# A change to a kernel

A Trainium2 kernel in raw Bass. Each change is traced through the code before it is run; then its result is given, and at the end why.

## The inputs

From the reference program:

~~~python
kernel_name = 'mk_adaln_ffn_d1_seqx_r2_35e75b'
~~~

The reference program's inputs, by name, type and shape:

~~~text
x: float32 [2, 2048, 512]
cond_1024: float32 [2, 512]
L0_cond_Wq: float32 [512, 512]
L0_cond_bq: float32 [512]
L0_cond_Wk: float32 [512, 512]
L0_cond_bk: float32 [512]
L0_cond_Wv: float32 [512, 512]
L0_cond_bv: float32 [512]
L0_cond_Wo: float32 [512, 512]
L0_cond_bo: float32 [512]
L0_ffn_wqkv: float32 [2, 512, 1536]
L0_ffn_q_scale: float32 [2, 64]
L0_ffn_k_scale: float32 [2, 64]
L0_ffn_wo: float32 [2, 512, 512]
L0_ffn_ln_g: float32 [2, 512]
L0_ffn_ln_b: float32 [2, 512]
L0_ffn_w1: float32 [2, 512, 2730]
L0_ffn_b1: float32 [2, 2730]
L0_ffn_w2: float32 [2, 1365, 512]
L0_ffn_b2: float32 [2, 512]
~~~

## The kernel

This version passes the check below. Parts that the changes do not touch are left out, as marked.

~~~python
from contextlib import ExitStack
import numpy as np
import concourse.bass as bass
from concourse import mybir
F32 = mybir.dt.float32
F32R = mybir.dt.float32r
I32 = mybir.dt.int32
ALU = mybir.AluOpType
ACT = mybir.ActivationFunctionType
AX_X = mybir.AxisListType.X
P = 128
QUAD = 4
RSQRT_SEED = float(0x5F3759DF)
MASKED = -1.0e37
START = 1
def rope_tables(n, dim, window):
    half = np.arange(0, dim, 2, dtype=np.float32)
# ... lines 18 to 34 left out
def adaln_ffn_program(nc, x, cond, wqT, bq, wk, bk, wvT, bv, woT, bo,
                      wqkv, q_scale, k_scale, wo, ln_g, ln_b, w1, b1, w2, b2, out):
    B, N, D = x.shape
    L, _, QKV = wqkv.shape
    HD = q_scale.shape[1]
    INNER = QKV // 3
    H = INNER // HD
    HID = w2.shape[1]
    CH = 16
    CHD = D // CH
    KT_ = D // P
    PAIRS = INNER // P
    TB = N // P
    TILES = B * TB
    BLOCKS = TILES // QUAD
    BPB = TB // QUAD
    HM = -(-HID // P)
    ROWS = [min(P, HID - m * P) for m in range(HM)]
    WIN = 3
    SLOTS = QUAD + WIN - 1
# ... lines 55 to 61 stand in the diff
    rope_dram = nc.inline_tensor(np.ascontiguousarray(rope).reshape(P, TB * 4 * HD), "rope_const").ap()
    mask_dram = nc.inline_tensor(band_masks().reshape(P, 3 * WIN * P), "mask_const").ap()
    head_of = (np.arange(D).reshape(KT_, P).T[:, :, None] // CHD == np.arange(CH)[None, None, :])
    headmask_dram = nc.inline_tensor(
        np.ascontiguousarray((head_of / np.sqrt(CHD)).astype(np.float32)).reshape(P, KT_ * CH), "headmask_const").ap()
    x_in = nc.dram_tensor("x_layer_in", (SROWS, D), F32).ap()
    x_mid = nc.dram_tensor("x_after_attention", (SROWS, D), F32).ap()
    x_rows = x.rearrange("b n d -> (b n) d")
    out_rows = out.rearrange("b n d -> (b n) d")
    ctx = ExitStack()
    sems = []
    def sem(name):
        sems.append(ctx.enter_context(nc.semaphore(name)))
        return sems[-1]
    def sb_in(stack):
        return lambda name, shape, dt=F32: stack.enter_context(nc.sbuf_tensor(name, shape, dt))
    def pair(sb, name, shape):
        return sb(name + "_hi", shape, F32R), sb(name + "_lo", shape, F32R)
    with ctx:
# ... lines 81 to 83 left out
        out_tiles = sb("out_tiles", [P, 2, D])
        bank = [ctx.enter_context(nc.psum_tensor(f"bank{i}", [P, 512], F32)) for i in range(2)]
        pt_banks = ctx.enter_context(nc.psum_tensor("bank23", [P, 2, 512], F32))
        bank += [pt_banks[:, 0, :], pt_banks[:, 1, :]]
        bank += [ctx.enter_context(nc.psum_tensor(f"bank{i}", [P, 512], F32)) for i in range(4, 8)]
        with ExitStack() as st:
            s = sb_in(st)
            c_wv = pair(s, "c_wv", [P, KT_, 2, CW])
            c_wo = pair(s, "c_wo", [P, KT_, D])
            c_wq = s("c_wq", [P, KT_, D])
            c_wk = s("c_wk", [P, KT_, D])
            c_wv_raw = s("c_wv_raw", [P, KT_, D])
            c_wo_raw = s("c_wo_raw", [P, KT_, D])
            c_cond = s("c_cond", [P, KT_, B])
            c_bq = s("c_bq", [P, KT_])
            c_bk = s("c_bk", [P, KT_])
            c_bk_wide = s("c_bk_wide", [P, KT_, P])
            c_headmask = s("c_headmask", [P, KT_, CH])
            c_bv = s("c_bv", [P, D])
            c_bo = s("c_bo", [P, D])
            c_qT = s("c_qT", [P, KT_, B])
            c_qblk = s("c_qblk", [P, KT_, B, CH])
            c_A = s("c_A", [P, KT_, B * CH])
            c_c = s("c_c", [P, B * CH])
            c_x = s("c_x", [P, QUAD, D])
            zero = s("zero", [P, D])
            c_xT = pair(s, "c_xT", [P, 2, KT_, P])
            c_att = s("c_att", [P, 2, CH])
            c_tmp = s("c_tmp", [P, 2, D])
            c_ctx = s("c_ctx", [P, 2, D])
            c_ctxT = pair(s, "c_ctxT", [P, 2, KT_, P])
# ... lines 115 to 145 left out
        with ExitStack() as st:
# ... lines 147 to 149 left out
            f_x = s("f_x", [P, 2, D])
            f_stage1 = s("f_stage1", [P, 2, 2, KT_, P])
            f_stage2 = s("f_stage2", [P, 2, D])
            f_b2 = s("f_b2", [P, D])
# ... lines 154 to 159 left out
            f_w2 = pair(s, "f_w2", [P, HM, D])
            f_hraw = s("f_hraw", [P, 2, QUAD * P])
            f_hT = pair(s, "f_hT", [P, 2, KT_, QUAD * P])
# ... lines 163 to 172 stand in the diff
        c_Ab_lo = sem("c_Ab_lo"); c_xT_mm = sem("c_xT_mm"); c_xT_hi = sem("c_xT_hi"); c_xT_lo = sem("c_xT_lo")
        c_v_mm = sem("c_v_mm"); c_att_add = sem("c_att_add"); c_att_set = sem("c_att_set"); c_v_biased = sem("c_v_biased")
        c_ctx_set = sem("c_ctx_set"); c_ctxT_mm = sem("c_ctxT_mm"); c_ctxT_hi = sem("c_ctxT_hi")
        c_ctxT_lo = sem("c_ctxT_lo"); c_o_mm = sem("c_o_mm"); c_o_set = sem("c_o_set")
        c_stored = [sem(f"c_stored{i}") for i in range(2)]
# ... lines 178 to 213 left out
        def row_of_tile(x):
            return x * P + x // TB
        def here(x):
            return 0 <= x < TILES
        def load_shifted(sp, src, dst, row, done):
            sp.dma_start(dst[:, 0:HALF], src[bass.ds(row + 1, P), 0:HALF]).then_inc(done, 16)
            sp.dma_start(dst[:, HALF:D], src[bass.ds(row, P), HALF:D]).then_inc(done, 16)
# ... lines 221 to 224 left out
        def stage_up(eng, l, m):
            for side in range(2):
                c0 = side * HID + m * P
# ... lines 228 to 236 left out
        assert HM == 11 and BLOCKS % 2 == 0
        def pair_of(u, what):
            return 4 + 2 * ((SLOT[what] + u * len(SLOT)) % 2)
        def waits_end(eng):
            eng.sem_inc(waits_over[eng.engine], 1)
        def three_passes(pe, dst, w, m, start, stop):
            pe.matmul(dst, w[0], m[0], start=start, stop=False)
            pe.matmul(dst, w[0], m[1], start=False, stop=False)
            return pe.matmul(dst, w[1], m[0], start=False, stop=stop)
        ctx.enter_context(nc.allow_non_contiguous_dma(reason="small vectors laid along the partitions"))
        block = ctx.enter_context(nc.Block())
# ... lines 248 to 266 stand in the diff
                        sp.dma_start(scratch[b * BROWS:b * BROWS + 1, :], zero[0:1, :]).then_inc(pads_out, 16)
# ... lines 268 to 288 stand in the diff
                    sp.wait_ge(f_stored[i], START + l * (BLOCKS * 32))
                    waits_end(sp)
                sp.wait_ge(f_hT_lo, START + l * FHTS)
                sp.wait_ge(f_hT_hi, START + l * FHTS)
                waits_end(sp)
                def load_h(x):
                    if x >= QUAD:
                        sp.wait_ge(a_hT_mm, START + l * TILES + x - QUAD + 1)
                    load_shifted(sp, x_in, a_h[:, x % QUAD, :], row_of_tile(x), a_h_in[x % QUAD])
                def load_res(x):
                    if x >= 2:
                        sp.wait_ge(a_out_set, START + l * TILES + x - 1)
                    sp.dma_start(a_res[:, x % 2, :], x_in[row_of_tile(x) + 1:row_of_tile(x) + 1 + P, :])\
                      .then_inc(a_res_in[x % 2], 16)
                def store(x):
                    sp.wait_ge(a_out_set, START + l * TILES + x + 1)
                    sp.dma_start(x_mid[row_of_tile(x) + 1:row_of_tile(x) + 1 + P, :], out_tiles[:, x % 2, :])\
                      .then_inc(a_stored[x % 2], 16)
# ... lines 307 to 356 left out
            def feed(l):
# ... lines 358 to 370 left out
                for m in range(HM):
# ... lines 372 to 379 left out
                    if m == 0:
                        for side in range(2):
                            c0 = side * HID
# ... lines 383 to 388 left out
                        sp.dma_start(f_b2[:], b2[bass.ds(l, 1), :].to_broadcast([P, D])).then_inc(f_small_in, 16)
                for blk in range(0, BLOCKS):
                    n = l * BLOCKS + blk
                    for j in range(QUAD):
                        sp.wait_ge(f_stored[j], START + n * 32)
                        sp.dma_start(f_res[:, j, :], x_mid[bass.ds(row_of(blk, j) + 1, P), :])\
                          .then_inc(f_res_in[j], 16)
                    for j in range(QUAD):
                        sp.wait_ge(f_res_step, START + 2 * (n * QUAD + j - 2 + 1) if j >= 2 else START + 2 * n * QUAD)
                        sp.dma_start(f_x[:, j % 2, :], x_rows[bass.ds((blk * QUAD + j) * P, P), :])\
                          .then_inc(f_x_in[j % 2], 16)
                    for j in range(QUAD):
                        sp.wait_ge(f_out_set, START + n * QUAD + j + 1)
# ... lines 402 to 408 stand in the diff
                feed(l)
            for i in range(QUAD):
                sp.wait_ge(f_stored[i], START + L * (BLOCKS * 32))
            sp.wait_ge(f_h_in, START + L * (BLOCKS + 1) * 32)
        @block.tensor
        def _(pe):
            def transpose_tile(dst, src):
                for k in range(KT_):
# ... lines 417 to 503 stand in the diff
                def h_T(x):
                    pe.wait_ge(a_h_in[x % QUAD], START + (l * BLOCKS + x // QUAD + 1) * 32)
# ... lines 506 to 521 left out
                def project(which, x, done):
# ... lines 523 to 525 left out
                    for k in range(KT_):
                        mm = three_passes(pe, work[:], [a_hT[i][:, x % 2, k, :] for i in range(2)],
                                          [a_w[which][i][:, k, :] for i in range(2)], k == 0, k == KT_ - 1)
                    mm.then_inc(done, 1)
# ... lines 530 to 545 left out
                def project_out(x):
# ... lines 547 to 555 left out
                    for k in range(PAIRS):
                        mm = three_passes(pe, work[:], [a_OT[i][:, k, :] for i in range(2)],
# ... lines 558 to 631 left out
            def feed(l):
                def h_T(k, dst):
                    for j in range(QUAD):
                        mm = pe.transpose(dst[:, j * P:(j + 1) * P], f_h[:, j, k * P:(k + 1) * P], ident[:])
# ... lines 636 to 639 left out
                def one_block(blk, u):
                    n = l * BLOCKS + blk
                    nh = l * FHTS + (blk + 1) * KT_
                    def up(m):
# ... lines 644 to 650 left out
                        for which, dst, done in ((0, pair_of(u, m), f_a_mm), (1, pair_of(u, m) + 1, f_g_mm)):
                            pe.wait_ge(f_w1_hi, START + l * HM + m + 1)
                            pe.wait_ge(f_w1_lo, START + l * HM + m + 1)
                            c0 = which * HID + m * P
                            for k in range(KT_):
                                mm = three_passes(pe, bank[dst][0:ROWS[m], :],
# ... lines 657 to 659 left out
                    def next_h_T(k):
                        if k == 0:
                            pe.wait_ge(f_h_normed, START + (l * (BLOCKS + 1) + blk + 2) * QUAD)
# ... lines 663 to 667 left out
                    def down(m):
# ... lines 669 to 672 left out
                        for j in range(QUAD):
                            if m == 0:
                                pe.wait_ge(f_out_set, START + n * QUAD)
                            mm = three_passes(pe, bank[j][:],
                                              [f_u[i][0:ROWS[m], m % 2, j * P:(j + 1) * P] for i in range(2)],
                                              [f_w2[i][0:ROWS[m], m, :] for i in range(2)], m == 0, m == HM - 1)
                        mm.then_inc(f_w2_mm, 1)
# ... lines 680 to 687 left out
                    down(HM - 2)
                    down(HM - 1)
# ... lines 690 to 696 stand in the diff
                feed(l)
# ... lines 698 to 740 stand in the diff
                turn, work = bank[6], bank[7]
                def square(which, x):
# ... lines 743 to 745 left out
                def q_copy(x):
                    act.wait_ge(a_q_rotated, START + G + x)
                    act.activation(a_qraw[:], work[:], ACT.Copy).then_inc(a_q_copied, 1)
                def k_copy(x):
                    act.wait_ge(a_k_rotated, START + G + x)
                    act.activation(a_kraw[:], work[:], ACT.Copy).then_inc(a_k_copied, 1)
                def h_T(x):
                    act.wait_ge(a_hT_mm, START + G + x + 1)
                    act.activation(a_hT[0][:, x % 2, :, :], quarters(turn[:]), ACT.Copy).then_inc(a_hT_hi, 1)
                def q_T(x):
                    act.wait_ge(a_QT_mm, START + G + x + 1)
                    act.activation(a_QT[0][:, x % 2, :, :], quarters(turn[:]), ACT.Copy).then_inc(a_QT_hi, 1)
                def k_T(x):
                    slot = x % QUAD + WIN - 1
                    act.wait_ge(a_KT_mm, START + G + x + 1)
                    act.activation(a_KT[0][:, :, slot * P:(slot + 1) * P], quarters(turn[:]), ACT.Copy).then_inc(a_KT_hi, 1)
                def value(x):
                    act.wait_ge(a_v_mm, START + G + x + 1)
                    act.activation(a_V[0][:, x % QUAD + WIN - 1, :], work[:], ACT.Copy).then_inc(a_V_hi, 1)
# ... lines 765 to 832 left out
            def feed(l):
# ... lines 834 to 842 left out
                for i in range(2):
                    act.wait_ge(a_stored[i], START + (l + 1) * (TILES // 2 * 16))
                for k in range(KT_):
                    act.wait_ge(f_hT_raw, START + l * FHTS + k + 1)
                    act.activation(f_hT[0][:, 0, k, :], f_hraw[:, k % 2, :], ACT.Copy).then_inc(f_hT_hi, 1)
                def one_block(blk, u):
                    n = l * BLOCKS + blk
                    act.wait_ge(f_hT_mm, START + l * FHTS + blk * KT_ + KT_)
                    load_shifted_block(act, x_mid, f_h, row_of(blk + 1, 0), f_h_in)
                    def h_T(k):
                        act.wait_ge(f_hT_raw, START + l * FHTS + (blk + 1) * KT_ + k + 1)
                        if k == 0:
                            act.wait_ge(f_g_mm, START + n * HM)
                        act.activation(f_hT[0][:, 1 - u, k, :], f_hraw[:, k % 2, :], ACT.Copy).then_inc(f_hT_hi, 1)
                    for m in range(HM):
                        act.wait_ge(f_g_mm, START + n * HM + m + 1)
                        act.wait_ge(f_u_raw, START + (n * HM + m - 1 if m >= 2 else n * HM))
                        act.activation(f_gate[0:ROWS[m], m % 2, :], bank[pair_of(u, m) + 1][0:ROWS[m], :], ACT.Gelu,
# ... lines 861 to 863 left out
                        act.activation(f_u[0][0:ROWS[m], m % 2, :], f_uraw[0:ROWS[m], m % 2, :], ACT.Copy)\
# ... lines 865 to 869 left out
                            h_T(2)
                            h_T(3)
# ... lines 872 to 878 stand in the diff
                feed(l)
        @block.vector
        def _(dve):
# ... lines 882 to 968 stand in the diff
                turn, work = bank[6], bank[7]
                def sums(which, x):
                    dve.wait_ge((a_q_squared, a_k_squared)[which], START + G + x + 1)
                    dve.wait_ge(a_norms_set, START + G + x)
                    dve.tensor_reduce(a_ss[:, which * H:(which + 1) * H], a_sq[:, which, :].rearrange("p (h d) -> p h d", d=HD),
                                      AX_X, ALU.add).then_inc(a_ss_set, 1)
                def k_norm(x):
# ... lines 976 to 978 left out
                    dve.tensor_tensor(heads, heads, a_rs[:, H:2 * H].unsqueeze(2).to_broadcast([P, H, HD]), ALU.mult)\
# ... lines 980 to 984 left out
                def q_T(x):
                    dve.wait_ge(a_QT_hi, START + G + x + 1)
                    dve.tensor_tensor(a_QT[1][:, x % 2, :, :], quarters(turn[:]), a_QT[0][:, x % 2, :, :], ALU.subtract).then_inc(a_QT_lo, 1)
                def k_T(x):
                    slot = x % QUAD + WIN - 1
                    dve.wait_ge(a_KT_hi, START + G + x + 1)
                    dve.tensor_tensor(a_KT[1][:, :, slot * P:(slot + 1) * P], quarters(turn[:]),
                                      a_KT[0][:, :, slot * P:(slot + 1) * P], ALU.subtract).then_inc(a_KT_lo, 1)
# ... lines 993 to 1075 left out
            def feed(l):
# ... lines 1077 to 1127 left out
                def one_block(blk, u):
# ... lines 1129 to 1148 left out
                    def result(j):
                        dve.wait_ge(f_w2_mm, START + (n + 1) * HM)
                        dve.wait_ge(f_res_step, START + 2 * (n * QUAD + j + 1))
                        dve.tensor_tensor(f_res[:, j, :], bank[j][:], f_res[:, j, :], ALU.add).then_inc(f_out_set, 1)
# ... lines 1153 to 1157 left out
                    for m in range(HM):
# ... lines 1159 to 1161 left out
                        if m == 3:
                            scale(l * (BLOCKS + 1) + blk + 1)
# ... lines 1164 to 1172 left out
                            residual(3)
                    for j in range(QUAD):
                        result(j)
# ... lines 1176 to 1182 stand in the diff
                feed(l)
        @block.gpsimd
        def _(pool):
            def attention(l):
                G = l * TILES
                RS = 14
                halves = lambda a: a.rearrange("p (h t d) -> p h t d", h=H, t=2)
                table = lambda x, c: a_rope[:, x % TB:x % TB + 1, c, :].rearrange("p a (t d) -> p a t d", t=2)\
                    .to_broadcast([P, H, 2, HD // 2])
# ... lines 1192 to 1245 left out
            def feed(l):
                for m in range(HM):
# ... lines 1248 to 1255 left out
                    for side in range(2):
                        lo = pool.tensor_tensor(wide(1)[:, side], raw[:, side], wide(0)[:, side], ALU.subtract)
                        if side == 0:
                            lo.then_inc(f_w1_hi, 1)
                        else:
                            lo.then_inc(f_w1_lo, 1)
# ... lines 1262 to 1264 left out
                        pool.tensor_copy(f_w2[0][0:ROWS[m], m, :], f_stage2[0:ROWS[m], m % 2, :]).then_inc(f_w2_hi, 1)
                    pool.wait_ge(f_w2_hi, START + l * HM + m + 1)
                    pool.tensor_tensor(f_w2[1][0:ROWS[m], m, :], f_stage2[0:ROWS[m], m % 2, :], f_w2[0][0:ROWS[m], m, :],
# ... lines 1268 to 1274 stand in the diff
_INS = ["x", "cond_1024", "L0_cond_Wq", "L0_cond_bq", "L0_cond_Wk", "L0_cond_bk", "L0_cond_Wv", "L0_cond_bv",
        "L0_cond_Wo", "L0_cond_bo", "L0_ffn_wqkv", "L0_ffn_q_scale", "L0_ffn_k_scale", "L0_ffn_wo", "L0_ffn_ln_g",
        "L0_ffn_ln_b", "L0_ffn_w1", "L0_ffn_b1", "L0_ffn_w2", "L0_ffn_b2"]
# ... lines 1278 to 1295 left out
~~~

## The check

Each version is built for the chip and then run in the instruction-level simulator with its race detector on. The run must end, and the outputs must be finite and agree with the reference within bounds. A version can fail by a data race, a semaphore race, a deadlock, NaN or inf, wrong values, a read of memory that it has not written, or a refusal by the build. The simulator fills memory that was never written with NaN and refuses most reads of bytes that still belong to an earlier tile.

## Change 1, to the kernel above

~~~diff
--- before.py
+++ after.py
@@ -55,7 +55,8 @@
     HALF = D // 2
     BROWS = N + 1
     SROWS = B * BROWS + QUAD * P + 1
-    CW = HALF + CH // 2
+    CA = CH // 2
+    CW = CA + HALF + CA
     assert HD * 2 == P and D == 4 * P and INNER == 4 * P and TB % QUAD == 0 and CHD * CH == D
     ident_dram = nc.inline_tensor(np.eye(P, dtype=np.float32), "identity_const").ap()
     rope = rope_tables(N, HD, 256).reshape(TB, P, 4, HD).transpose(1, 0, 2, 3)
@@ -163,10 +164,9 @@
             f_gate = s("f_gate", [P, 2, QUAD * P])
             f_uraw = s("f_uraw", [P, 2, QUAD * P])
             f_u = pair(s, "f_u", [P, 2, QUAD * P])
-        started = ctx.enter_context(nc.semaphore("started"))
         waits_over = {eng.engine: sem(f"waits_over{i}") for i, eng in enumerate((nc.sync, nc.tensor, nc.vector, nc.gpsimd))}
         ident_in = sem("ident_in"); zero_set = sem("zero_set"); pads_out = sem("pads_out")
-        c_small_in = sem("c_small_in"); c_wq_in = sem("c_wq_in"); c_wk_in = sem("c_wk_in")
+        c_q_in = sem("c_q_in"); c_bk_in = sem("c_bk_in"); c_bias_in = sem("c_bias_in"); c_wq_in = sem("c_wq_in"); c_wk_in = sem("c_wk_in")
         c_wv_in = sem("c_wv_in"); c_wo_in = sem("c_wo_in"); c_x_in = [sem(f"c_x_in{i}") for i in range(QUAD)]
         c_bk_set = sem("c_bk_set"); c_q_mm = sem("c_q_mm"); c_q_set = sem("c_q_set"); c_A_mm = sem("c_A_mm")
         c_A_set = sem("c_A_set"); c_wvo_hi = sem("c_wvo_hi"); c_wvo_lo = sem("c_wvo_lo"); c_Ab_hi = sem("c_Ab_hi")
@@ -248,19 +248,23 @@
         @block.sync
         def _(sp):
             def condition():
+                def store(t):
+                    sp.wait_ge(c_o_set, START + t + 1)
+                    sp.dma_start(x_in[row_of_tile(t) + 1:row_of_tile(t) + 1 + P, :], out_tiles[:, t % 2, :])\
+                      .then_inc(c_stored[t % 2], 16)
+                for k in range(KT_):
+                    sp.dma_start(c_wq[:, k, :], wqT[k * P:(k + 1) * P, :]).then_inc(c_wq_in, 16)
+                    if k == 0:
+                        sp.dma_start(c_cond[:], cond).then_inc(c_q_in, 16)
                 sp.dma_start(ident[:], ident_dram).then_inc(ident_in, 16)
-                for r in range(QUAD):
+                sp.dma_start(c_x[:, 0, :], x_rows[0:P, :]).then_inc(c_x_in[0], 16)
+                sp.dma_start(c_bq[:], bq.rearrange("(k p) -> p k", p=P)).then_inc(c_q_in, 16)
+                sp.dma_start(c_headmask[:], headmask_dram.rearrange("p (k h) -> p k h", k=KT_)).then_inc(c_q_in, 16)
+                sp.dma_start(c_wv_raw[:], wvT.rearrange("(k p) n -> p k n", p=P)).then_inc(c_wv_in, 16)
+                for r in range(1, QUAD):
                     sp.dma_start(c_x[:, r, :], x_rows[r * P:(r + 1) * P, :]).then_inc(c_x_in[r], 16)
-                sp.dma_start(c_wq[:], wqT.rearrange("(k p) n -> p k n", p=P)).then_inc(c_wq_in, 16)
-                sp.dma_start(c_cond[:], cond).then_inc(c_small_in, 16)
-                sp.dma_start(c_bq[:], bq.rearrange("(k p) -> p k", p=P)).then_inc(c_small_in, 16)
-                sp.dma_start(c_bk[:], bk.rearrange("(k p) -> p k", p=P)).then_inc(c_small_in, 16)
-                sp.dma_start(c_headmask[:], headmask_dram.rearrange("p (k h) -> p k h", k=KT_)).then_inc(c_small_in, 16)
-                sp.dma_start(c_wk[:], wk.rearrange("(k p) n -> p k n", p=P)).then_inc(c_wk_in, 16)
-                sp.dma_start(c_wv_raw[:], wvT.rearrange("(k p) n -> p k n", p=P)).then_inc(c_wv_in, 16)
-                sp.dma_start(c_bv[:], bv.unsqueeze(0).to_broadcast([P, D])).then_inc(c_small_in, 16)
-                sp.dma_start(c_bo[:], bo.unsqueeze(0).to_broadcast([P, D])).then_inc(c_small_in, 16)
-                sp.dma_start(c_wo_raw[:], woT.rearrange("(k p) n -> p k n", p=P)).then_inc(c_wo_in, 16)
+                sp.dma_start(c_bv[:], bv.unsqueeze(0).to_broadcast([P, D])).then_inc(c_bias_in, 16)
+                sp.dma_start(c_bo[:], bo.unsqueeze(0).to_broadcast([P, D])).then_inc(c_bias_in, 16)
                 sp.wait_ge(zero_set, START + 1)
                 for scratch in (x_in, x_mid):
                     for b in range(B):
@@ -268,21 +272,17 @@
                     for r in range(QUAD):
                         sp.dma_start(scratch[B * BROWS + r * P:B * BROWS + (r + 1) * P, :], zero[:]).then_inc(pads_out, 16)
                     sp.dma_start(scratch[SROWS - 1:SROWS, :], zero[0:1, :]).then_inc(pads_out, 16)
-                for b in range(B):
-                    for blk in range(0, BPB):
-                        tile0 = (b * BPB + blk) * QUAD
-                        for j in range(QUAD):
-                            sp.wait_ge(c_o_set, START + tile0 + j + 1)
-                            sp.dma_start(x_in[bass.ds(b * BROWS + 1 + (blk * QUAD + j) * P, P), :],
-                                         out_tiles[:, j % 2, :]).then_inc(c_stored[j % 2], 16)
-                            nxt = (b * BPB + blk + 1) if b + 1 < B else (b * BPB) + (blk + 1) % BPB
-                            sp.wait_ge(c_xT_mm, START + tile0 + j + 1)
-                            sp.dma_start(c_x[:, j, :], x_rows[bass.ds((nxt * QUAD + j) * P, P), :])\
-                              .then_inc(c_x_in[j], 16)
+                for t in range(TILES):
+                    if t + QUAD < TILES:
+                        sp.wait_ge(c_xT_mm, START + t + 1)
+                        sp.dma_start(c_x[:, t % QUAD, :], x_rows[(t + QUAD) * P:(t + QUAD + 1) * P, :])\
+                          .then_inc(c_x_in[t % QUAD], 16)
+                    if t >= 2:
+                        store(t - 2)
+                store(TILES - 2)
+                store(TILES - 1)
                 for i in range(2):
                     sp.wait_ge(c_stored[i], START + TILES // 2 * 16)
-                for j in range(QUAD):
-                    sp.wait_ge(c_x_in[j], START + (BLOCKS + 1) * 16)
                 sp.wait_ge(pads_out, START + 16 * 2 * (B + QUAD + 1))
             def attention(l):
                 for i in range(QUAD):
@@ -402,7 +402,6 @@
                         sp.dma_start(x_in[bass.ds(row_of(blk, j) + 1, P), :], f_res[:, j, :]).then_inc(f_stored[j], 16)
                         sp.dma_start(out_rows[bass.ds((blk * QUAD + j) * P, P), :], f_res[:, j, :])\
                           .then_inc(f_stored[j], 16)
-            sp.wait_ge(started, 1)
             condition()
             for l in range(0, L):
                 attention(l)
@@ -417,87 +416,77 @@
                     mm = pe.transpose(dst[:, k * P:(k + 1) * P], src[:, k * P:(k + 1) * P], ident[:])
                 return mm
             def condition():
-                pe.wait_ge(ident_in, START + 16)
-                pe.wait_ge(c_small_in, START + 6 * 16)
-                pe.wait_ge(c_wq_in, START + 16)
+                pe.wait_ge(c_q_in, START + 3 * 16)
+                for k in range(KT_):
+                    pe.wait_ge(c_wq_in, START + (k + 1) * 16)
                 for m in range(KT_):
                     for k in range(KT_):
-                        mm = pe.matmul(bank[0][:, m * B:(m + 1) * B], c_wq[:, k, m * P:(m + 1) * P], c_cond[:, k, :],
+                        mm = pe.matmul(bank[6][:, m * B:(m + 1) * B], c_wq[:, k, m * P:(m + 1) * P], c_cond[:, k, :],
                                        start=(k == 0), stop=(k == KT_ - 1))
                 mm.then_inc(c_q_mm, 1)
+                pe.wait_ge(ident_in, START + 16)
+                pe.wait_ge(c_x_in[0], START + 16)
+                transpose_tile(bank[7], c_x[:, 0, :]).then_inc(c_xT_mm, 1)
                 pe.wait_ge(c_q_set, START + 2)
                 pe.wait_ge(c_wk_in, START + 16)
-                pe.wait_ge(c_bk_set, START + 1)
                 for k in range(KT_):
                     for m in range(KT_):
                         mm = pe.matmul(bank[1][:, k * B * CH:(k + 1) * B * CH], c_wk[:, m, k * P:(k + 1) * P],
                                        c_qblk[:, m, :, :].rearrange("p b h -> p (b h)"),
                                        start=(m == 0), stop=(m == KT_ - 1))
+                pe.wait_ge(c_bk_set, START + 1)
                 for m in range(KT_):
                     mm = pe.matmul(bank[2][:, 0:B * CH], c_bk_wide[:, m, :],
                                    c_qblk[:, m, :, :].rearrange("p b h -> p (b h)"),
                                    start=(m == 0), stop=(m == KT_ - 1))
                 mm.then_inc(c_A_mm, 1)
-                for b in range(B):
-                    for blk in range(0, BPB):
-                        t0 = (b * BPB + blk) * QUAD
-                        n0 = b * BPB + blk
-                        def x_T(j):
-                            pe.wait_ge(c_x_in[j], START + (n0 + 1) * 16)
-                            pe.wait_ge(c_xT_lo, START + t0 + j)
-                            pe.wait_ge(c_xT_hi, START + t0 + j)
-                            transpose_tile(bank[0], c_x[:, j, :]).then_inc(c_xT_mm, 1)
-                        def v(j):
-                            pe.wait_ge(c_xT_hi, START + t0 + j + 1)
-                            pe.wait_ge(c_xT_lo, START + t0 + j + 1)
-                            if j < 2:
-                                pe.wait_ge(c_ctx_set, START + 2 * t0)
-                            else:
-                                pe.wait_ge(c_ctx_set, START + 2 * (t0 + j - 1))
-                            for half in range(2):
-                                for k in range(KT_):
-                                    mm = three_passes(pe, bank[2 + 2 * (j % 2) + half][:, 0:CW],
-                                                      [c_xT[i][:, j % 2, k, :] for i in range(2)],
-                                                      [c_wv[i][:, k, half, :] for i in range(2)],
-                                                      k == 0, k == KT_ - 1)
-                                mm.then_inc(c_v_mm, 1)
-                        def ctx_T(j):
-                            pe.wait_ge(c_ctx_set, START + 2 * (t0 + j + 1))
-                            pe.wait_ge(c_ctxT_lo, START + t0 + j)
-                            pe.wait_ge(c_ctxT_hi, START + t0 + j)
-                            transpose_tile(bank[1], c_ctx[:, j % 2, :]).then_inc(c_ctxT_mm, 1)
-                        def o(j):
-                            pe.wait_ge(c_ctxT_hi, START + t0 + j + 1)
-                            pe.wait_ge(c_ctxT_lo, START + t0 + j + 1)
-                            if j < 2:
-                                pe.wait_ge(c_o_set, START + t0)
-                            else:
-                                pe.wait_ge(c_o_set, START + t0 + j - 1)
-                            for k in range(KT_):
-                                mm = three_passes(pe, bank[6 + j % 2][:],
-                                                  [c_ctxT[i][:, j % 2, k, :] for i in range(2)],
-                                                  [c_wo[i][:, k, :] for i in range(2)], k == 0, k == KT_ - 1)
-                            mm.then_inc(c_o_mm, 1)
-                        x_T(0)
-                        pe.wait_ge(c_Ab_hi, START + b + 1)
-                        pe.wait_ge(c_Ab_lo, START + b + 1)
+                def x_T(t):
+                    pe.wait_ge(c_x_in[t % QUAD], START + (t // QUAD + 1) * 16)
+                    pe.wait_ge(c_xT_lo, START + t)
+                    transpose_tile(bank[6], c_x[:, t % QUAD, :]).then_inc(c_xT_mm, 1)
+                def v(t):
+                    b = t // TB
+                    pe.wait_ge(c_xT_hi, START + t + 1)
+                    pe.wait_ge(c_xT_lo, START + t + 1)
+                    if t >= 2:
+                        pe.wait_ge(c_ctx_set, START + t - 1)
+                    if t == 0:
+                        pe.wait_ge(c_Ab_hi, START + 1)
+                        pe.wait_ge(c_Ab_lo, START + 1)
+                        pe.wait_ge(c_wvo_hi, START + 1)
+                        pe.wait_ge(c_wvo_lo, START + 1)
+                    for half in range(2):
+                        for k in range(KT_):
+                            mm = three_passes(pe, bank[2 + 2 * (t % 2) + half][:, 0:CA + HALF],
+                                              [c_xT[i][:, t % 2, k, :] for i in range(2)],
+                                              [c_wv[i][:, k, half, b * CA:b * CA + CA + HALF] for i in range(2)],
+                                              k == 0, k == KT_ - 1)
+                        mm.then_inc(c_v_mm, 1)
+                def ctx_T(t):
+                    pe.wait_ge(c_ctx_set, START + t + 1)
+                    pe.wait_ge(c_ctxT_lo, START + t)
+                    transpose_tile(bank[7], c_ctx[:, t % 2, :]).then_inc(c_ctxT_mm, 1)
+                def o(t):
+                    pe.wait_ge(c_ctxT_hi, START + t + 1)
+                    pe.wait_ge(c_ctxT_lo, START + t + 1)
+                    if t == 0:
                         pe.wait_ge(c_wvo_hi, START + 2)
                         pe.wait_ge(c_wvo_lo, START + 2)
-                        x_T(1)
-                        v(0)
-                        x_T(2)
-                        v(1)
-                        ctx_T(0)
-                        x_T(3)
-                        v(2)
-                        ctx_T(1)
-                        o(0)
-                        v(3)
-                        ctx_T(2)
-                        o(1)
-                        ctx_T(3)
-                        o(2)
-                        o(3)
+                    if t >= 2:
+                        pe.wait_ge(c_o_set, START + t - 1)
+                    for k in range(KT_):
+                        mm = three_passes(pe, bank[t % 2][:], [c_ctxT[i][:, t % 2, k, :] for i in range(2)],
+                                          [c_wo[i][:, k, :] for i in range(2)], k == 0, k == KT_ - 1)
+                    mm.then_inc(c_o_mm, 1)
+                for t in range(TILES + 2):
+                    if t + 1 < TILES:
+                        x_T(t + 1)
+                    if t < TILES:
+                        v(t)
+                    if 0 <= t - 1 < TILES:
+                        ctx_T(t - 1)
+                    if t >= 2:
+                        o(t - 2)
             def attention(l):
                 G = l * TILES
                 turn, work = bank[6], bank[7]
@@ -690,7 +679,6 @@
                 for two in range(0, BLOCKS // 2):
                     one_block(two * 2, 0)
                     one_block(two * 2 + 1, 1)
-            pe.wait_ge(started, 1)
             condition()
             for l in range(0, L):
                 attention(l)
@@ -698,43 +686,44 @@
         @block.scalar
         def _(act):
             def condition():
+                act.dma_start(c_wk[:], wk.rearrange("(k p) n -> p k n", p=P)).then_inc(c_wk_in, 16)
+                act.dma_start(c_bk[:], bk.rearrange("(k p) -> p k", p=P)).then_inc(c_bk_in, 16)
+                act.dma_start(c_wo_raw[:], woT.rearrange("(k p) n -> p k n", p=P)).then_inc(c_wo_in, 16)
+                act.wait_ge(c_xT_mm, START + 1)
+                act.activation(c_xT[0][:, 0, :, :], bank[7][:].rearrange("p (k n) -> p k n", k=KT_),
+                               ACT.Copy).then_inc(c_xT_hi, 1)
                 for n, (raw_in, parts) in enumerate(((c_wv_in, None), (c_wo_in, None))):
                     act.wait_ge(raw_in, START + 16)
                     if n == 0:
                         for half in range(2):
-                            cp = act.activation(c_wv[0][:, :, half, 0:HALF],
+                            cp = act.activation(c_wv[0][:, :, half, CA:CA + HALF],
                                                 c_wv_raw[:, :, half * HALF:(half + 1) * HALF], ACT.Copy)
                     else:
+                        act.wait_ge(c_A_set, START + 1)
+                        for b in range(B):
+                            for half in range(2):
+                                a_part = act.activation(c_wv[0][:, :, half, b * (CA + HALF):b * (CA + HALF) + CA],
+                                                        c_A[:, :, b * CH + half * CA:b * CH + (half + 1) * CA], ACT.Copy)
+                        a_part.then_inc(c_Ab_hi, 1)
                         cp = act.activation(c_wo[0][:], c_wo_raw[:], ACT.Copy)
                     cp.then_inc(c_wvo_hi, 1)
-                for b in range(B):
-                    act.wait_ge(c_A_set, START + 1)
-                    if b > 0:
-                        act.wait_ge(c_v_mm, START + 2 * b * TB)
-                    for half in range(2):
-                        cp = act.activation(c_wv[0][:, :, half, HALF:CW],
-                                            c_A[:, :, b * CH + half * (CH // 2):b * CH + (half + 1) * (CH // 2)], ACT.Copy)
-                    cp.then_inc(c_Ab_hi, 1)
-                    for blk in range(0, BPB):
-                        t0 = (b * BPB + blk) * QUAD
-                        def x_T(j):
-                            act.wait_ge(c_xT_mm, START + t0 + j + 1)
-                            act.wait_ge(c_v_mm, START + (2 * (t0 if j < 2 else t0 + j - 1)))
-                            act.activation(c_xT[0][:, j % 2, :, :], bank[0][:].rearrange("p (k n) -> p k n", k=KT_),
-                                           ACT.Copy).then_inc(c_xT_hi, 1)
-                        def ctx_T(j):
-                            act.wait_ge(c_ctxT_mm, START + t0 + j + 1)
-                            act.wait_ge(c_o_mm, START + (t0 if j < 2 else t0 + j - 1))
-                            act.activation(c_ctxT[0][:, j % 2, :, :], bank[1][:].rearrange("p (k n) -> p k n", k=KT_),
-                                           ACT.Copy).then_inc(c_ctxT_hi, 1)
-                        x_T(0)
-                        x_T(1)
-                        x_T(2)
-                        ctx_T(0)
-                        x_T(3)
-                        ctx_T(1)
-                        ctx_T(2)
-                        ctx_T(3)
+                def x_T(t):
+                    act.wait_ge(c_xT_mm, START + t + 1)
+                    if t >= 2:
+                        act.wait_ge(c_v_mm, START + 2 * (t - 1))
+                    act.activation(c_xT[0][:, t % 2, :, :], bank[6][:].rearrange("p (k n) -> p k n", k=KT_),
+                                   ACT.Copy).then_inc(c_xT_hi, 1)
+                def ctx_T(t):
+                    act.wait_ge(c_ctxT_mm, START + t + 1)
+                    if t >= 2:
+                        act.wait_ge(c_o_mm, START + t - 1)
+                    act.activation(c_ctxT[0][:, t % 2, :, :], bank[7][:].rearrange("p (k n) -> p k n", k=KT_),
+                                   ACT.Copy).then_inc(c_ctxT_hi, 1)
+                for t in range(TILES + 1):
+                    if t + 1 < TILES:
+                        x_T(t + 1)
+                    if t >= 1:
+                        ctx_T(t - 1)
             def attention(l):
                 G = l * TILES
                 quarters = lambda ap: ap.rearrange("p (k n) -> p k n", k=4)
@@ -872,7 +861,6 @@
                 for two in range(0, BLOCKS // 2):
                     one_block(two * 2, 0)
                     one_block(two * 2 + 1, 1)
-            act.wait_ge(started, 1)
             condition()
             for l in range(0, L):
                 attention(l)
@@ -882,87 +870,85 @@
             def condition():
                 dve.memset(zero[:], 0.0).then_inc(zero_set, 1)
                 dve.memset(f_last_cell[:], -1.0).then_inc(f_last_set, 1)
-                dve.wait_ge(c_small_in, START + 6 * 16)
-                dve.tensor_copy(c_bk_wide[:], c_bk[:].unsqueeze(2).to_broadcast([P, KT_, P])).then_inc(c_bk_set, 1)
+                dve.wait_ge(c_q_in, START + 3 * 16)
                 dve.wait_ge(c_q_mm, START + 1)
-                dve.tensor_tensor(c_qT[:], bank[0][:, 0:KT_ * B].rearrange("p (k b) -> p k b", k=KT_),
+                dve.tensor_tensor(c_qT[:], bank[6][:, 0:KT_ * B].rearrange("p (k b) -> p k b", k=KT_),
                                   c_bq[:].unsqueeze(2).to_broadcast([P, KT_, B]), ALU.add).then_inc(c_q_set, 1)
                 dve.wait_ge(c_q_set, START + 1)
                 dve.tensor_tensor(c_qblk[:], c_headmask[:].unsqueeze(2).to_broadcast([P, KT_, B, CH]),
                                   c_qT[:].unsqueeze(3).to_broadcast([P, KT_, B, CH]), ALU.mult).then_inc(c_q_set, 1)
+                dve.wait_ge(c_bk_in, START + 16)
+                dve.tensor_copy(c_bk_wide[:], c_bk[:].unsqueeze(2).to_broadcast([P, KT_, P])).then_inc(c_bk_set, 1)
+                dve.wait_ge(c_xT_hi, START + 1)
+                dve.tensor_tensor(c_xT[1][:, 0, :, :], bank[7][:].rearrange("p (k n) -> p k n", k=KT_),
+                                  c_xT[0][:, 0, :, :], ALU.subtract).then_inc(c_xT_lo, 1)
+                dve.wait_ge(c_wvo_hi, START + 1)
+                for half in range(2):
+                    lo = dve.tensor_tensor(c_wv[1][:, :, half, CA:CA + HALF], c_wv_raw[:, :, half * HALF:(half + 1) * HALF],
+                                           c_wv[0][:, :, half, CA:CA + HALF], ALU.subtract)
+                lo.then_inc(c_wvo_lo, 1)
                 dve.wait_ge(c_A_mm, START + 1)
                 dve.tensor_copy(c_A[:], bank[1][:, 0:KT_ * B * CH].rearrange("p (k n) -> p k n", k=KT_))
                 dve.tensor_copy(c_c[:], bank[2][:, 0:B * CH]).then_inc(c_A_set, 1)
-                for n in range(2):
-                    dve.wait_ge(c_wvo_hi, START + n + 1)
-                    if n == 0:
-                        for half in range(2):
-                            lo = dve.tensor_tensor(c_wv[1][:, :, half, 0:HALF], c_wv_raw[:, :, half * HALF:(half + 1) * HALF],
-                                                   c_wv[0][:, :, half, 0:HALF], ALU.subtract)
-                    else:
-                        lo = dve.tensor_tensor(c_wo[1][:], c_wo_raw[:], c_wo[0][:], ALU.subtract)
-                    lo.then_inc(c_wvo_lo, 1)
                 dve.wait_ge(c_A_set, START + 1)
+                dve.wait_ge(c_Ab_hi, START + 1)
                 for b in range(B):
-                    dve.wait_ge(c_Ab_hi, START + b + 1)
                     for half in range(2):
-                        lo = dve.tensor_tensor(c_wv[1][:, :, half, HALF:CW],
-                                               c_A[:, :, b * CH + half * (CH // 2):b * CH + (half + 1) * (CH // 2)],
-                                               c_wv[0][:, :, half, HALF:CW], ALU.subtract)
-                    lo.then_inc(c_Ab_lo, 1)
-                    for blk in range(0, BPB):
-                        t0 = (b * BPB + blk) * QUAD
-                        def x_T(j):
-                            dve.wait_ge(c_xT_hi, START + t0 + j + 1)
-                            dve.tensor_tensor(c_xT[1][:, j % 2, :, :], bank[0][:].rearrange("p (k n) -> p k n", k=KT_),
-                                              c_xT[0][:, j % 2, :, :], ALU.subtract).then_inc(c_xT_lo, 1)
-                        def context(j):
-                            dve.wait_ge(c_v_mm, START + 2 * (t0 + j + 1))
-                            par = j % 2
-                            vb = [bank[2 + 2 * par], bank[3 + 2 * par]]
-                            for half in range(2):
-                                hs = slice(half * (CH // 2), (half + 1) * (CH // 2))
-                                dve.tensor_tensor(c_att[:, par, hs], vb[half][:, HALF:CW],
-                                                  c_c[:, b * CH + half * (CH // 2):b * CH + (half + 1) * (CH // 2)],
-                                                  ALU.add).then_inc(c_att_add, 1)
-                            for half in range(2):
-                                cs = slice(half * HALF, (half + 1) * HALF)
-                                dve.tensor_tensor(c_tmp[:, par, cs], vb[half][:, 0:HALF], c_bv[:, cs], ALU.add)\
-                                   .then_inc(c_v_biased, 1)
-                            dve.wait_ge(c_att_add, START + 2 * (t0 + j + 1))
-                            dve.tensor_scalar(c_att[:, par, :], c_att[:, par, :], 0.0, 1.0, ALU.max, ALU.min)\
-                               .then_inc(c_att_set, 1)
-                            dve.wait_ge(c_v_biased, START + 2 * (t0 + j + 1))
-                            dve.wait_ge(c_att_set, START + t0 + j + 1)
-                            dve.wait_ge(c_ctxT_mm, START + (t0 if j < 2 else t0 + j - 1))
-                            dve.tensor_tensor(c_ctx[:, par, :].rearrange("p (h d) -> p h d", h=CH),
-                                              c_tmp[:, par, :].rearrange("p (h d) -> p h d", h=CH),
-                                              c_att[:, par, :].unsqueeze(2).to_broadcast([P, CH, CHD]), ALU.mult)\
-                               .then_inc(c_ctx_set, 2)
-                        def ctx_T(j):
-                            dve.wait_ge(c_ctxT_hi, START + t0 + j + 1)
-                            dve.tensor_tensor(c_ctxT[1][:, j % 2, :, :], bank[1][:].rearrange("p (k n) -> p k n", k=KT_),
-                                              c_ctxT[0][:, j % 2, :, :], ALU.subtract).then_inc(c_ctxT_lo, 1)
-                        def o(j):
-                            dve.wait_ge(c_o_mm, START + t0 + j + 1)
-                            dve.wait_ge(c_stored[j % 2], START + (t0 // 2 + j // 2) * 16)
-                            dve.tensor_tensor(out_tiles[:, j % 2, :], bank[6 + j % 2][:], c_bo[:], ALU.add).then_inc(c_o_set, 1)
-                        x_T(0)
-                        x_T(1)
-                        context(0)
-                        x_T(2)
-                        context(1)
-                        ctx_T(0)
-                        x_T(3)
-                        context(2)
-                        ctx_T(1)
-                        o(0)
-                        context(3)
-                        ctx_T(2)
-                        o(1)
-                        ctx_T(3)
-                        o(2)
-                        o(3)
+                        c0 = b * (CA + HALF)
+                        lo = dve.tensor_tensor(c_wv[1][:, :, half, c0:c0 + CA],
+                                               c_A[:, :, b * CH + half * CA:b * CH + (half + 1) * CA],
+                                               c_wv[0][:, :, half, c0:c0 + CA], ALU.subtract)
+                lo.then_inc(c_Ab_lo, 1)
+                def x_T(t):
+                    dve.wait_ge(c_xT_hi, START + t + 1)
+                    dve.tensor_tensor(c_xT[1][:, t % 2, :, :], bank[6][:].rearrange("p (k n) -> p k n", k=KT_),
+                                      c_xT[0][:, t % 2, :, :], ALU.subtract).then_inc(c_xT_lo, 1)
+                def context(t):
+                    b, par = t // TB, t % 2
+                    dve.wait_ge(c_v_mm, START + 2 * (t + 1))
+                    v0, a0 = (CA, 0) if b == 0 else (0, HALF)
+                    vb = [bank[2 + 2 * par], bank[3 + 2 * par]]
+                    for half in range(2):
+                        hs = slice(half * CA, (half + 1) * CA)
+                        dve.tensor_tensor(c_att[:, par, hs], vb[half][:, a0:a0 + CA],
+                                          c_c[:, b * CH + half * CA:b * CH + (half + 1) * CA],
+                                          ALU.add).then_inc(c_att_add, 1)
+                    for half in range(2):
+                        cs = slice(half * HALF, (half + 1) * HALF)
+                        dve.tensor_tensor(c_tmp[:, par, cs], vb[half][:, v0:v0 + HALF], c_bv[:, cs], ALU.add)\
+                           .then_inc(c_v_biased, 1)
+                    dve.wait_ge(c_att_add, START + 2 * (t + 1))
+                    dve.tensor_scalar(c_att[:, par, :], c_att[:, par, :], 0.0, 1.0, ALU.max, ALU.min)\
+                       .then_inc(c_att_set, 1)
+                    dve.wait_ge(c_v_biased, START + 2 * (t + 1))
+                    dve.wait_ge(c_att_set, START + t + 1)
+                    if t >= 2:
+                        dve.wait_ge(c_ctxT_mm, START + t - 1)
+                    dve.tensor_tensor(c_ctx[:, par, :].rearrange("p (h d) -> p h d", h=CH),
+                                      c_tmp[:, par, :].rearrange("p (h d) -> p h d", h=CH),
+                                      c_att[:, par, :].unsqueeze(2).to_broadcast([P, CH, CHD]), ALU.mult)\
+                       .then_inc(c_ctx_set, 1)
+                def ctx_T(t):
+                    dve.wait_ge(c_ctxT_hi, START + t + 1)
+                    dve.tensor_tensor(c_ctxT[1][:, t % 2, :, :], bank[7][:].rearrange("p (k n) -> p k n", k=KT_),
+                                      c_ctxT[0][:, t % 2, :, :], ALU.subtract).then_inc(c_ctxT_lo, 1)
+                def o(t):
+                    dve.wait_ge(c_o_mm, START + t + 1)
+                    dve.wait_ge(c_stored[t % 2], START + t // 2 * 16)
+                    dve.tensor_tensor(out_tiles[:, t % 2, :], bank[t % 2][:], c_bo[:], ALU.add).then_inc(c_o_set, 1)
+                for t in range(TILES + 2):
+                    if t + 1 < TILES:
+                        x_T(t + 1)
+                    if t == 0:
+                        dve.wait_ge(c_wvo_hi, START + 2)
+                        dve.tensor_tensor(c_wo[1][:], c_wo_raw[:], c_wo[0][:], ALU.subtract).then_inc(c_wvo_lo, 1)
+                        dve.wait_ge(c_bias_in, START + 2 * 16)
+                    if t < TILES:
+                        context(t)
+                    if 0 <= t - 1 < TILES:
+                        ctx_T(t - 1)
+                    if t >= 2:
+                        o(t - 2)
             def attention(l):
                 G = l * TILES
                 quarters = lambda ap: ap.rearrange("p (k n) -> p k n", k=4)
@@ -1176,7 +1162,6 @@
                 for two in range(0, BLOCKS // 2):
                     one_block(two * 2, 0)
                     one_block(two * 2 + 1, 1)
-            dve.wait_ge(started, 1)
             condition()
             for l in range(0, L):
                 attention(l)
@@ -1268,7 +1253,6 @@
                                        ALU.subtract).then_inc(f_w2_lo, 1)
             for s in sems:
                 pool.sem_inc(s, START)
-            pool.sem_inc(started, 1)
             for l in range(0, L):
                 attention(l)
                 feed(l)
~~~

### Trace

1. Hunks in order.
- Constants: `CA = CH // 2` = 8 and `CW = CA + HALF + CA` = 272 (was 264).
- Semaphores: `started` is gone. `c_small_in` splits into `c_q_in`, `c_bk_in` and `c_bias_in`.
- Sync: `c_wq` arrives in four DMAs on `c_wq_in`. `c_x`, `c_wv_raw` and the biases are reordered, and a tile loop with `store(t-2)` replaces the block loop. The final waits on `c_x_in` go.
- PE: q goes to bank 6, the first transpose to bank 7, later x transposes to bank 6, ctx transposes to bank 7, v to banks 2..5 and o to banks 0/1. `c_ctx_set` now counts 1 per tile.
- Act: issues the `c_wk`, `c_bk` and `c_wo_raw` DMAs, and writes both A parts once.
- DVE: the same pipeline, reordered.
- Pool: `sem_inc(started, 1)` is removed, as are the four `wait_ge(started, 1)`.

2. Weight layout. With D=512, HALF=256. For b=0 A is at columns 0..7 and V at 8..263; for b=1 A is at `b * (CA + HALF)` = 264..271. The PE reads `b * CA:b * CA + CA + HALF`: 0..263 for b=0, 8..271 for b=1. In PSUM, b=0 gives A at 0 and V at 8; b=1 gives V at 0 and A at 256, matching `v0, a0`. This fits two batches. A v result is 264 fp32 = 1056 bytes, inside one 2 KiB bank. Growth of the pair is 2·4·2·8·4 = 512 bytes per partition, small.

3. Does bank 6 or 7 collide at the start? q is in bank 6 and DVE reads it into `c_qT` before `c_q_set`. `x_T(1)` writes bank 6 only after `c_xT_lo >= START+1`, an increment DVE issues later than the waited q_set. Bank 7 is read by Act, then by DVE (`c_xT_hi` wait). `ctx_T(0)` needs `c_ctx_set >= START+1`, later still on DVE. Closed.

4. Banks 1 and 2. DVE copies c_A and c_c, then increments `c_A_set`. `v(0)` waits for `c_Ab_lo`, which follows a wait on `c_A_set`, so bank 2 is free. `o(1)` on bank 1 comes later. `o(2)` reuses bank 0 after `c_o_set >= START+1`, which is o(0) read. `v(2)` reuses banks 2/3 after `c_ctx_set >= START+1`; context(0) waited for both bias adds first. Closed.

5. SBUF slots. Act `x_T(2)` overwrites `c_xT[0]` slot 0 after `c_v_mm >= START+2`, both halves of v(0), and v(0) had waited for lo. `ctx_T(2)` waits for `c_o_mm >= START+1`. `context(2)` waits for `c_ctxT_mm >= START+1`. `o(2)` waits for `c_stored[0] >= START+16`. The reload of `c_x[:, 0]` for tile 4 waits for `c_xT_mm >= START+1`. PE's x_T(4) waits for `c_x_in[0] >= START+32`. Each slot has its wait.

6. Does the pipeline stall? PE t=0: x_T(1), v(0); t=1: x_T(2), v(1), ctx_T(0); t=2: x_T(3), v(2), ctx_T(1), o(0). DVE t=1: lo of 2, context(1), lo ctx(0); t=2: lo of 3, context(2), lo ctx(1), o(0). Act t=2: x_T(3), ctx_T(1). Every wait names an earlier step. Sync at t=4 waits for x_T(4), which PE issues in its t=3, before store(2). The last stores take TILES-2 and TILES-1. In the prologue, Act needs `c_A_set` only after `c_wvo_hi` 1, which DVE needs before c_A. No cycle is seen. Unprinted pool or Act lines that might wait on the old `c_ctx_set` total cannot be judged.

7. `c_wq_in`. Sync issues four DMAs with `.then_inc(c_wq_in, 16)` and no wait among them. PE runs `pe.wait_ge(c_wq_in, START + (k + 1) * 16)`, values 17, 33, 49, 65. Can 17 be met by different increments? Yes: the Trainium skill's DMA page says each DMA's up to sixteen engines post +1 independently, completion is not FIFO per issuing engine, and two in-flight DMAs sharing a semaphore can fill each other's count. So 17 may come from parts of k=0 and k=1. The data is safe, since matmuls start only after 65, the full total. The first three waits are nevertheless ambiguous, which is a semaphore race in itself.

8. `started`. Previously no engine touched a semaphore until pool had done every `pool.sem_inc(s, START)`. Now DMAs and engines increment concurrently with pool. Are the totals still exact? `c_q_in` 49 needs everything: exact. `c_wq_in` 17 can also be met by 17 DMA increments without pool's one. `c_v_mm`: DVE waits for 3 for tile 0, while PE may have issued v(0) twice and v(1) once, because v(1) does not wait for context(0). Pool's increment of `c_v_mm` comes after that of `c_xT_lo` in the list, and `v(0)` and `x_T(2)` wait only for semaphores no later than `c_xT_lo`. So 3 can be met by START+2 or by 3 PE increments. Such a substitution is late rather than early, so data stays right. As a semaphore matter the base increment is no longer ordered with those waits.

9. Does something close step 8? For `c_o_set`, DVE's o(0) waits for `c_stored[0] >= START`, created later in the list, so pool is past `c_o_set`: closed there. No such line exists for `c_wq_in` or `c_v_mm`.

10. Weighing. Layout, banks, slots and progress all hold on the printed lines, so values should be right. What remains are the intermediate waits on `c_wq_in` over four DMAs in flight, certain in structure and met first by PE, and the base increments unordered after `started` went. A detector that treats DMAs of one queue as ordered and START as harmless would let it through. The forecast is a semaphore race.

Verdict before the run: it fails with a semaphore race (chance of passing: 33 in 100).

### Result

The version failed with a semaphore race.

~~~text
SemaphoreRace: PE (I-1487) waits for semaphore $110 c_wq_in >= 17, which can be met by Pool (I-39787) (incremented it to 17) and also by SP (I-56) (incremented it to 65): on hardware the wait may pass after either.
~~~

## Trying a fix

Steps 7 and 8 found this: PE's I-1487 is the 17 wait on `c_wq_in`; Pool's I-39787 is the `START` increment, SP's I-56 the DMA increment reaching 65. The repair needs one full-count wait and `started` before PE's first wait, which also covers `c_v_mm`.

~~~diff
--- before.py
+++ after.py
@@ -165,4 +165,5 @@
             f_uraw = s("f_uraw", [P, 2, QUAD * P])
             f_u = pair(s, "f_u", [P, 2, QUAD * P])
+        started = ctx.enter_context(nc.semaphore("started"))
         waits_over = {eng.engine: sem(f"waits_over{i}") for i, eng in enumerate((nc.sync, nc.tensor, nc.vector, nc.gpsimd))}
         ident_in = sem("ident_in"); zero_set = sem("zero_set"); pads_out = sem("pads_out")
@@ -417,7 +418,7 @@
                 return mm
             def condition():
+                pe.wait_ge(started, 1)
                 pe.wait_ge(c_q_in, START + 3 * 16)
-                for k in range(KT_):
-                    pe.wait_ge(c_wq_in, START + (k + 1) * 16)
+                pe.wait_ge(c_wq_in, START + KT_ * 16)
                 for m in range(KT_):
                     for k in range(KT_):
@@ -1254,4 +1255,5 @@
             for s in sems:
                 pool.sem_inc(s, START)
+            pool.sem_inc(started, 1)
             for l in range(0, L):
                 attention(l)
~~~

The 65 wait counts all four DMAs and Pool's increment. PE's increments now follow every base increment; Act and DVE reach their pipelines through waits on PE, and SP its tile loop. Earlier DMA counts are awaited whole, and the `c_x` reloads follow PE's waits. Early loads stay early. The risks are two more semaphores than the first version held, and a left-out line relying on a direct `started` wait or an old condition count. Chance of passing: 80 in 100.

The patched version passed the check.

The run confirms the two parts together; the patched version was not run on a chip. It cures the fault: the single wait needs all of its contributors, and the gate orders the base increments before the tile pipeline, where `c_v_mm` lay open. It orders more than the message asks for: PE's q matmuls, and the work of DVE and Act that waits on PE, now start after Pool's whole list. No run tested the full-count wait without `started`, or shows that `c_v_mm` would have been reported.

## Why change 1 failed

The deciding rule: an increment that a wait for at least a count did not count, and that can help meet it in place of a counted one, is safe only when ordered after the wait, or after the increments that the wait counted. The message objects to two possible last contributors: the wait for 17 leaves increments of the later DMAs uncounted, and nothing orders them after the wait or after the increments that it counted. Before the change, one DMA loaded `c_wq`, PE waited for its whole count, and `started` put the base increments first. For this pair only the checker objects: by the code no matmul reads `c_wq` before the wait for the full 65.

The trace in hindsight. The forecast was right. Step 7 decided it with the partial counts, and step 8 supplied the partner that the message names. Step 10 put the DMA mixture before the lost `started`; the message pairs Pool with SP, so the lost `started` let Pool's increment be one of the pair, while the partial count is what leaves later increments uncounted. The result settles the doubt whether the detector treats START as harmless: it does not. Step 8's second place, `c_v_mm`, is not in the message; the patched version closes it, since `pe.wait_ge(started, 1)` precedes all of PE's increments. Step 2 assumed two batches, and step 6 left unprinted waits open.

To carry over. When one load is split into several DMAs on one semaphore, or a start gate over base increments is removed, list every contribution to each wait: a wait for the full total is sound, while at a partial value each increment that the wait does not count, and that can help meet it in place of a counted one, must be ordered after the wait, or after the increments that it counts.
